# A change to a kernel

A Trainium2 kernel in raw Bass. Each change is traced through the code before it is run; then its result is given, and at the end why.

## The inputs

From the reference program:

~~~python
kernel_name = 'mk_recurrent_d2_jaxref_r4_040c70'
~~~

The reference program's inputs, by name, type and shape:

~~~text
L0_attn_x: float32 [1, 2048, 512]
L0_attn_Wk: float32 [512, 512]
L0_attn_Wv: float32 [512, 512]
L0_attn_Wr: float32 [512, 512]
L0_attn_Wo: float32 [512, 512]
L0_attn_tm_k: float32 [1, 1, 512]
L0_attn_tm_v: float32 [1, 1, 512]
L0_attn_tm_r: float32 [1, 1, 512]
L0_attn_time_decay: float32 [512]
L0_attn_time_first: float32 [512]
L0_attn_ln_g: float32 [512]
L0_attn_ln_b: float32 [512]
L0_ffn_gate_w: float32 [2, 512]
L0_ffn_w_gate: float32 [2, 2048, 512]
L0_ffn_w_up: float32 [2, 2048, 512]
L0_ffn_w_down: float32 [2, 512, 2048]
L1_attn_Wq_sem: float32 [512, 512]
L1_attn_Wk_sem: float32 [512, 128]
L1_attn_Wq_geo: float32 [512, 512]
L1_attn_Wk_geo: float32 [512, 128]
L1_attn_Wv: float32 [512, 256]
L1_attn_Wo: float32 [1024, 512]
L1_attn_logit_scale: float32 [16]
L1_ffn_shared_w1: float32 [2, 512, 352]
L1_ffn_shared_b1: float32 [2, 352]
L1_ffn_shared_w2: float32 [2, 352, 512]
L1_ffn_shared_b2: float32 [2, 512]
L1_ffn_routed_w1: float32 [16, 512, 352]
L1_ffn_routed_b1: float32 [16, 352]
L1_ffn_routed_w2: float32 [16, 352, 512]
L1_ffn_routed_b2: float32 [16, 512]
L1_ffn_centroids: float32 [16, 512]
L1_ffn_bias: float32 [16]
~~~

## The kernel

This version passes the check below. Parts that the changes do not touch are left out, as marked.

~~~python
from contextlib import ExitStack
import concourse.bass as bass
from concourse import mybir
F32 = mybir.dt.float32
F32R = mybir.dt.float32r
ALU = mybir.AluOpType
ACT = mybir.ActivationFunctionType
AX = mybir.AxisListType
P = 128
D = 512
KC = D // P
T = 2048
NT = T // P
TB = 4
BLK = T // TB
TPB = BLK // P
WCOLS = 3072
HI, LO = 0, 1
PASSES = [(HI, HI), (HI, LO), (LO, HI)]
def f32(ap):
    return ap.bitcast(F32)
class Pools:
    def __init__(self, nc, ctx, tag):
        self.nc, self.ctx, self.tag, self.sems = nc, ctx, tag, []
        ctx.callback(self.give_back)
    def sb(self, name, shape, dt=F32):
        return self.ctx.enter_context(self.nc.sbuf_tensor(f"{self.tag}_{name}", shape, dt))
    def ps(self, name, shape, dt=F32):
        return self.ctx.enter_context(self.nc.psum_tensor(f"{self.tag}_ps_{name}", shape, dt))
    def sem(self, name):
        self.sems.append(self.nc.alloc_semaphore(f"{self.tag}_{name}"))
        return self.sems[-1]
    def give_back(self):
        self.nc.clear_and_free_semaphores(self.sems)
        self.nc.all_engine_barrier()
class Chain:
    def __init__(self, eng, sem, base=0):
        self.eng, self.sem, self.n = eng, sem, base
    def __call__(self, ins):
        self.n = self.n + 1
        ins.then_inc(self.sem, 1)
        self.eng.wait_ge(self.sem, self.n)
def layernorm_stage(nc, tag, x_dram, ident_dram, keep, xT_dram=None):
    with ExitStack() as ctx:
        a = Pools(nc, ctx, tag)
        ident = a.sb("ident", [P, P])
        stats = a.sb("stats", [P, NT, 6])
        mv = a.sb("mv", [P, NT, 2])
        rstd = a.sb("rstd", [P, NT])
        eps = a.sb("eps", [P, 1])
        whole = [a.sb(f"whole{i}", [P, KC, BLK]) for i in range(2)] if xT_dram is not None else None
        banks = [a.ps(f"xT{i}", [P, KC, P]) for i in range(8)]
        s_wh = a.sem("whole_ready")
        s_st2 = [a.sem(f"whole_stored{i}") for i in range(2)]
        s_x = [a.sem(f"x_loaded{t}") for t in range(4)]
        s_id = a.sem("ident_loaded")
        s_eps = a.sem("eps_set")
# ... lines 58 to 64 stand in the diff
        s_lo = a.sem("lo_ready")
        block = ctx.enter_context(nc.Block())
        y, xn = keep.y, keep.xn
        @block.sync
        def _(sp):
            sp.dma_start(ident[:], ident_dram).then_inc(s_id, 16)
            for b in range(4):
                sp.dma_start(y[:, 4 * b:4 * b + 4, :], x_dram[512 * b:512 * b + 512, :]
                             .rearrange("(t p) d -> p t d", p=P)).then_inc(s_x[b], 16)
            if whole:
                for b in range(4):
                    sp.wait_ge(s_wh, 4 * b + 4)
# ... lines 77 to 117 stand in the diff
            for t in range(NT):
                pe.wait_ge(s_xn, t + 1)
                if t >= 8:
                    pe.wait_ge(s_lo, t - 7)
                for c in range(KC):
                    last = nc.tensor.transpose(banks[t % 8][:, c, :], y[:, t, c * P:(c + 1) * P], ident[:])
                last.then_inc(s_tr, 1)
def expert_stage(nc, tag, w_dram, groups, gated, gate_of, router, keep, finish):
    FC = 2 if gated else 3
    MATS = 2 if gated else 1
    NB = FC * MATS
    HID = FC * P
    DOWN = MATS * KC * HID
    steps = groups * TB
    with ExitStack() as ctx:
        a = Pools(nc, ctx, tag)
        raw = a.sb("raw", [P, WCOLS])
        w = [[a.sb(f"w{j}{'hl'[s]}", [P, WCOLS], F32R) for s in (HI, LO)] for j in range(2)]
        h = [[a.sb(f"h{j}{'hl'[s]}", [P, FC, BLK], F32R) for s in (HI, LO)] for j in range(2)]
        h32 = [a.sb(f"h32_{f}", [P, BLK]) for f in range(FC)]
        sil = [a.sb(f"silu{f}", [P, BLK]) for f in range(FC)] if gated else None
        hb = [a.ps(f"hid{b}", [P, BLK]) for b in range(NB)]
        yb = [a.ps(f"y{b}", [P, D]) for b in range(TPB)]
        s_raw = a.sem("raw_loaded")
        s_whi = a.sem("w_hi_ready")
        s_w = a.sem("w_ready")
        s_hid = a.sem("hidden_summed")
        s_sil = a.sem("silu_ready")
        s_h32 = a.sem("h32_ready")
        s_hhi = a.sem("h_hi_ready")
        s_h = a.sem("h_ready")
        s_y = a.sem("y_summed")
        s_yadd = a.sem("y_added")
        s_bias = a.sem("bias_ready")
        bias = None if gated else a.sb("bias_now", [P, 2, FC])
        env = router(a, yb, [*h32, *(sil or [])])
        fin = finish(a, s_yadd, (steps - TB) * TPB)
        block = ctx.enter_context(nc.Block())
        xn, y = keep.xn, keep.y
        def pairs(eng, body):
            body(0, True)
            with eng.Fori(1, groups // 2) as i:
                body(i, False)
        @block.sync
        def _(sp):
            env.sync(sp)
            def load(i, first):
                for j in range(2):
                    g = 2 * i + j
                    if not (first and j == 0):
                        sp.wait_ge(s_w, g)
                    sp.dma_start(raw[:], w_dram[g, :, :] if first else
                                 w_dram[bass.ds(g, 1), :, :].rearrange("g p n -> p (g n)")).then_inc(s_raw, 16)
            pairs(sp, load)
            fin.sync(sp)
        @block.gpsimd
        def _(pool):
            def weights_lo(g, j):
                pool.wait_ge(s_whi, g + 1)
                nc.gpsimd.tensor_tensor(w[j][LO][:], raw[:], f32(w[j][HI][:]), ALU.subtract).then_inc(s_w, 1)
            def hidden(i, first, last=False):
                for j in range(2):
                    for tb in range(TB):
                        k = (2 * i + j) * TB + tb
                        for f in range(FC):
                            pool.wait_ge(s_hhi, k * FC + f + 1)
                            nc.gpsimd.tensor_tensor(h[tb % 2][LO][:, f, :], h32[f][:], f32(h[tb % 2][HI][:, f, :]),
                                                    ALU.subtract).then_inc(s_h, 1)
                        if tb == 1 and j == 0:
                            weights_lo(2 * i + 1, 1)
                        if tb == 1 and j == 1 and not last:
                            weights_lo(2 * i + 2, 0)
            weights_lo(0, 0)
            hidden(0, True)
            with pool.Fori(1, groups // 2 - 1) as i:
                hidden(i, False)
            hidden(groups // 2 - 1, False, last=True)
        @block.scalar
        def _(act):
            def weights_hi(g, j, fresh):
                act.wait_ge(s_raw, 16 * g + 16)
                if not fresh:
                    act.wait_ge(s_y, TB * TPB * (g - 1))
                nc.scalar.copy(w[j][HI][:], raw[:]).then_inc(s_whi, 1)
            def hidden(i, first, last=False):
                for j in range(2):
                    g = 2 * i + j
                    if not gated:
                        src = env.b1[:, :, g] if first else env.b1[:, :, bass.ds(g, 1)].rearrange("p f g -> p (f g)")
                        nc.scalar.copy(bias[:, j, :], src).then_inc(s_bias, 1)
                    for tb in range(TB):
                        k = g * TB + tb
# ... lines 210 to 216 left out
                        else:
                            for f in range(FC):
# ... lines 219 to 223 left out
                                nc.scalar.activation(h32[f][:], hb[f][:], ACT.Relu, bias=bias[:, j, f:f + 1])\
                                  .then_inc(s_h32, 1)
                        for f in range(FC):
                            act.wait_ge(s_h32, k * FC + f + 1)
                            if f == 0 and not (first and j == 0 and tb < 2):
                                act.wait_ge(s_y, (k - 1) * TPB)
                            nc.scalar.copy(h[tb % 2][HI][:, f, :], h32[f][:]).then_inc(s_hhi, 1)
# ... lines 231 to 244 left out
        @block.vector
        def _(dve):
            env.vector(dve)
            def add_y(g, k, tb, dyn):
                for tt in range(TPB):
                    tile = tb * TPB + tt
                    dve.wait_ge(s_y, k * TPB + tt + 1)
                    gate = gate_of(env, g, tile, dyn)
                    nc.vector.scalar_tensor_tensor(y[:, tile, :], yb[tt][:], gate, y[:, tile, :],
                                                   ALU.mult, ALU.add).then_inc(s_yadd, 1)
            def work(i, first):
                for j in range(2):
                    for tb in range(TB):
                        g = 2 * i + j
                        k = g * TB + tb
                        if gated:
                            for f in range(FC):
                                dve.wait_ge(s_sil, k * FC + f + 1)
                                dve.wait_ge(s_hid, k * NB + 2 * f + 2)
                                if not (first and j == 0 and tb == 0):
                                    dve.wait_ge(s_h, (k - 1) * FC + f + 1)
                                nc.vector.tensor_tensor(h32[f][:], hb[2 * f + 1][:], sil[f][:],
                                                        ALU.mult).then_inc(s_h32, 1)
                        if first and j == 0 and tb == 0:
                            continue
                        add_y(g if tb else g - 1, k - 1, (tb - 1) % TB, not first)
            pairs(dve, work)
            add_y(groups - 1, steps - 1, TB - 1, False)
        @block.tensor
        def _(pe):
            env.tensor(pe)
            def hidden(j, tb, k, fresh):
                for f in range(FC):
                    for m in range(MATS):
                        b = f * MATS + m
                        if not fresh:
                            pe.wait_ge(s_h32, (k - 1) * FC + f + 1)
                        for c in range(KC):
                            col = (m * KC + c) * HID + f * P
                            for n, (p, q) in enumerate(PASSES):
                                last = nc.tensor.matmul(hb[b][:], w[j][p][:, col:col + P],
                                                        xn[q][:, c, tb * BLK:(tb + 1) * BLK],
                                                        start=(c == 0 and n == 0), stop=(c == KC - 1 and n == 2))
                        last.then_inc(s_hid, 1)
            def down(j, tb, k, fresh):
                pe.wait_ge(s_h, (k + 1) * FC)
                if fresh:
                    env.tensor_before_y(pe)
                for tt in range(TPB):
                    if not fresh:
                        pe.wait_ge(s_yadd, (k - 1) * TPB + tt + 1)
                    for f in range(FC):
                        for n, (p, q) in enumerate(PASSES):
                            last = nc.tensor.matmul(yb[tt][:], h[tb % 2][p][:, f, tt * P:(tt + 1) * P],
                                                    w[j][q][:, DOWN + f * D:DOWN + (f + 1) * D],
                                                    start=(f == 0 and n == 0), stop=(f == FC - 1 and n == 2))
                    last.then_inc(s_y, 1)
            def work(i, first):
                for j in range(2):
                    g = 2 * i + j
                    pe.wait_ge(s_w, g + 1)
                    for tb in range(TB):
                        k = g * TB + tb
                        fresh = first and j == 0
                        hidden(j, tb, k, fresh and tb == 0)
                        if fresh and tb == 0:
                            continue
                        down(j if tb else 1 - j, (tb - 1) % TB, k - 1, fresh and tb == 1)
            pairs(pe, work)
            down(1, TB - 1, steps - 1, False)
# ... lines 315 to 320 left out
def logits_tensor(nc, pe, keep, wt, s_wt, yb, lgT, s_lgT, ident, E, ps, s_lg):
    pe.wait_ge(s_wt, 1)
    for b in range(TB):
        for c in range(KC):
            for n, (p, q) in enumerate(PASSES):
                last = nc.tensor.matmul(yb[b][0:E, :], wt[p][:, c, :], keep.xn[q][:, c, b * BLK:(b + 1) * BLK],
                                        start=(c == 0 and n == 0), stop=(c == KC - 1 and n == 2))
        last.then_inc(s_lg, 1)
    pe.wait_ge(s_lgT, TB)
    for t in range(NT):
        last = nc.tensor.transpose(ps[:, t, :], lgT[t // TPB][:, t % TPB * P:(t % TPB + 1) * P], ident[0:E, 0:E])
    last.then_inc(s_lg, 1)
def top1_router(nc, gw_dram, ident_dram, groups, keep):
    E = 2
    def router(a, yb, free):
        env = Stage()
        raw = a.sb("gw_raw", [P, KC, E])
        gw = [a.sb(f"gw{'hl'[s]}", [P, KC, E], F32R) for s in (HI, LO)]
        lg = a.sb("logits", [P, NT, E])
        red = a.sb("red", [P, NT])
        pr = a.sb("probs", [P, E, NT])
        sel = a.sb("sel", [P, E, NT])
        env.gates = a.sb("gates", [P, groups, NT])
        ps = yb[0][:, 0:NT * E].rearrange("p (t e) -> p t e", e=E)
# ... lines 345 to 357 left out
        def vector(dve):
# ... lines 359 to 361 left out
            nc.vector.tensor_tensor(gw[LO][:], raw[:], f32(gw[HI][:]), ALU.subtract).then_inc(s_gw, 1)
            link(nc.vector.memset(keep.y[:], 0.0))
            dve.wait_ge(s_lg, TB + 1)
# ... lines 365 to 367 left out
            nc.vector.tensor_tensor(lg[:], lg[:], red[:].unsqueeze(2).to_broadcast([P, NT, E]),
                                    ALU.subtract).then_inc(s_d, 1)
            dve.wait_ge(s_e, 1)
            link(nc.vector.tensor_reduce(red[:], lg[:], AX.X, ALU.add))
            link(nc.vector.reciprocal(red[:], red[:]))
            link(nc.vector.tensor_tensor(pr[:].rearrange("p e t -> p t e"), lg[:],
                                         red[:].unsqueeze(2).to_broadcast([P, NT, E]), ALU.mult))
# ... lines 375 to 378 left out
            for e in range(E):
                link(nc.vector.tensor_copy(env.gates[:, e * half:(e + 1) * half, :],
                                           pr[:, e:e + 1, :].to_broadcast([P, half, NT])))
        def scalar(act):
            for b in range(TB):
                act.wait_ge(s_lg, b + 1)
                nc.scalar.copy(lgT[b], yb[b][0:E, :]).then_inc(s_lgT, 1)
# ... lines 386 to 393 left out
def silu_out(nc, out_dram, keep):
    def finish(a, s_yadd, y_before):
# ... lines 396 to 398 left out
        def scalar_block(act, b):
            for t in range(TPB * b, TPB * b + TPB):
                act.wait_ge(s_yadd, y_before + t + 1)
                nc.scalar.activation(keep.y[:, t, :], keep.y[:, t, :], ACT.Silu).then_inc(s_g, 1)
        def sync(sp):
            for b in range(TB):
                sp.wait_ge(s_g, TPB * (b + 1))
                sp.dma_start(out_dram[BLK * b:BLK * (b + 1), :].rearrange("(t p) d -> p t d", p=P),
                             keep.y[:, TPB * b:TPB * (b + 1), :]).then_inc(s_out, 16)
            sp.wait_ge(s_out, 16 * TB)
# ... lines 409 to 411 left out
def time_mix_stage(nc, w_dram, vec_dram, xT_dram, x_dram, g_dram, x1_dram):
# ... lines 413 to 415 left out
    with ExitStack() as ctx:
# ... lines 417 to 426 left out
        E = [a.sb(f"e{i}", [P, 4, BLK]) for i in range(2)]
# ... lines 428 to 431 left out
        rstd = a.sb("rstd", [P, BLK])
# ... lines 433 to 437 left out
        eps = a.sb("eps", [P, 1])
# ... lines 439 to 443 left out
        N = dict(k_sum=4, v_sum=4, r_sum=4, kv_read=8, r_gate=4, diff=1, mix_kv=8, mix_r=4, carry=1,
                 pp_scan=4, q=4, e2_arg=4, shifts=12, exps=4, f2v=4, scans=8, num=12, den=12, wkv=4,
                 mean_sum=1, centred=4, square=4, var_sum=1, std=1, rstd=1, normed=4, affine=4, gated=4,
                 s_sum=4, scaled=4, x1=4)
        S = {n: a.sem(n) for n in N}
        s_const = a.sem("vectors_loaded")
        s_w = a.sem("weights_loaded")
        s_x = a.sem("x_loaded")
# ... lines 452 to 455 left out
        block = ctx.enter_context(nc.Block())
# ... lines 457 to 462 left out
        def order(eng, load, diff, mix_kv, mix_r, kv, front, exps, back, mean, centre, variance, norm, output, gate):
# ... lines 464 to 503 left out
            with eng.Fori(1, TB - 1) as tb:
                steps(tb, True, True)
            steps(TB - 1, True, False)
            prev = waiter(eng, TB - 1)
            for step in (mean, centre, variance, norm):
                step(prev)
            output(prev, TB - 1)
        def nothing(*_):
            pass
        @block.sync
        def _(sp):
            sp.dma_start(vec[:], vec_dram).then_inc(s_const, 16)
            def load(tb):
                if isinstance(tb, int) and tb == 0:
                    sp.dma_start(x[:, :, 1:BLK + 1], xT_dram[:, :, 0:BLK]).then_inc(s_x, 16)
                    for m in range(4):
                        sp.dma_start(w[m][:], w_dram[m, :, :, :]).then_inc(s_w, 16)
                    return
                src = xT_dram[:, :, bass.ds(tb * BLK - 1, BLK + 1)] if not isinstance(tb, int) else \
                    xT_dram[:, :, tb * BLK - 1:(tb + 1) * BLK]
                waiter(sp, tb)("mix_r", 0)
                sp.dma_start(x[:], src).then_inc(s_x, 16)
            def output(wait, tb):
                def rows(t, tt):
                    row = (TPB * tb + tt) * P
                    return t[row:row + P, :] if isinstance(tb, int) else t[bass.ds(row, P), :]
                def fetch(tt):
                    if not (isinstance(tb, int) and tb == 0 and tt < 2):
                        sp.wait_ge(stored[tt % 2], 16 * (2 * tb + tt // 2))
                    sp.dma_start(g_in[tt % 2][:], rows(g_dram, tt)).then_inc(tiles_in[tt % 2], 16)
                    sp.dma_start(x_in[tt % 2][:], rows(x_dram, tt)).then_inc(tiles_in[tt % 2], 16)
                fetch(0)
                fetch(1)
                for tt in range(TPB):
                    wait("x1", tt + 1)
                    sp.dma_start(rows(x1_dram, tt), g_in[tt % 2][:]).then_inc(stored[tt % 2], 16)
                    if tt < 2:
                        fetch(tt + 2)
            order(sp, load, *[nothing] * 11, output, nothing)
            for i in range(2):
                sp.wait_ge(stored[i], 32 * TB)
        @block.gpsimd
        def _(pool):
            pool.wait_ge(s_zero, 5)
            def diff(wait, tb):
                pool.wait_ge(s_x, 16 * tb + 16)
                wait("mix_r", 0)
                nc.gpsimd.tensor_tensor(d[:], x[:, :, 1:BLK + 1], x[:, :, 0:BLK], ALU.subtract).then_inc(S["diff"], 1)
            def front(wait, tb, c):
                e = E[c % 2]
                pp = state[:, PP, c, :]
                wait("wkv", c - 1)
                wait("pp_scan", c + 1)
                nc.gpsimd.tensor_tensor(e[:, 0, :], pp[:, 0:BLK], pp[:, 1:BLK + 1], ALU.subtract)\
                  .then_inc(S["shifts"], 1)
                nc.gpsimd.tensor_tensor(e[:, 1, :], ks[c % 2][:], pp[:, 1:BLK + 1], ALU.subtract)\
                  .then_inc(S["shifts"], 1)
                wait("q", c + 1)
                nc.gpsimd.tensor_tensor(e[:, 2, :], pp[:, 0:BLK], q[c % 2][:], ALU.subtract).then_inc(S["shifts"], 1)
            def back(wait, c):
                e = E[c % 2]
                wait("exps", c + 1)
                wait("scans", 2 * c - 2)
                nc.gpsimd.tensor_tensor(f2v[c % 2][:], e[:, 1, :], vs[c % 2][:], ALU.mult).then_inc(S["f2v"], 1)
                wait("scans", 2 * c + 2)
                nc.gpsimd.tensor_tensor(e[:, 0, :], e[:, 2, :], state[:, AA, c, 0:BLK], ALU.mult).then_inc(S["num"], 1)
                nc.gpsimd.tensor_tensor(e[:, 1, :], e[:, 3, :], vs[c % 2][:], ALU.mult).then_inc(S["num"], 1)
                wait("num", 3 * c + 2)
                nc.gpsimd.tensor_tensor(e[:, 0, :], e[:, 0, :], e[:, 1, :], ALU.add).then_inc(S["num"], 1)
            def norm(wait):
                for c in range(KC):
                    wait("affine", c + 1)
                    nc.gpsimd.tensor_tensor(ln[:, c, :], ln[:, c, :], r[:, c, :], ALU.mult).then_inc(S["gated"], 1)
            order(pool, nothing, diff, nothing, nothing, nothing, front, nothing, back, nothing, nothing, nothing,
                  norm, nothing, nothing)
        @block.vector
        def _(dve):
            nc.vector.memset(mean_w[:], 1.0 / D).then_inc(s_zero, 1)
            nc.vector.memset(eps[:], 1e-5).then_inc(s_zero, 1)
# ... lines 583 to 607 left out
            def front(wait, tb, c):
# ... lines 609 to 619 left out
                nc.vector.scalar_tensor_tensor(E[c % 2][:, 3, :], k[:], vec[:, FIRST, c:c + 1], qq[:],
                                               ALU.add, ALU.subtract).then_inc(S["e2_arg"], 1)
            def back(wait, c):
# ... lines 623 to 635 left out
                nc.vector.reciprocal(qq[:], qq[:]).then_inc(S["den"], 1)
# ... lines 637 to 639 left out
            def centre(wait):
                wait("mean_sum", 1)
                for c in range(KC):
                    nc.vector.tensor_tensor(ln[:, c, :], wkv[:, c, :], mp[:], ALU.subtract).then_inc(S["centred"], 1)
            def norm(wait):
                wait("std", 1)
                nc.vector.reciprocal(rstd[:], rstd[:]).then_inc(S["rstd"], 1)
                wait("rstd", 1)
                for c in range(KC):
                    wait("square", c + 1)
                    nc.vector.tensor_tensor(ln[:, c, :], ln[:, c, :], rstd[:], ALU.mult).then_inc(S["normed"], 1)
            def output(wait, tb):
                for tt in range(TPB):
# ... lines 653 to 661 left out
        @block.scalar
        def _(act):
            act.wait_ge(s_const, 16)
            nc.scalar.activation(negew[:], vec[:, DECAY, :], ACT.Exp).then_inc(s_negew, 1)
            act.wait_ge(s_zero, 5)
            def kv(wait, tb, c):
                wait("num", 3 * c - 3)
                wait("e2_arg", c - 1)
                wait("k_sum", c + 1)
                nc.scalar.copy(ks[c % 2][:], kp[c % 2][:]).then_inc(S["kv_read"], 1)
                wait("v_sum", c + 1)
                nc.scalar.copy(vs[c % 2][:], vp[c % 2][:]).then_inc(S["kv_read"], 1)
            def exps(wait, c):
                wait("shifts", 3 * c + 3)
                wait("e2_arg", c + 1)
                nc.scalar.activation(E[c % 2][:], E[c % 2][:], ACT.Exp).then_inc(S["exps"], 1)
            def centre(wait):
                for c in range(KC):
                    wait("centred", c + 1)
                    nc.scalar.activation(sq[:, c, :], ln[:, c, :], ACT.Square).then_inc(S["square"], 1)
            def norm(wait):
                wait("var_sum", 1)
                nc.scalar.activation(rstd[:], qp[:], ACT.Sqrt, bias=eps[:]).then_inc(S["std"], 1)
                for c in range(KC):
                    wait("normed", c + 1)
                    nc.scalar.activation(ln[:, c, :], ln[:, c, :], ACT.Identity, bias=vec[:, LN_B, c:c + 1],
                                         scale=vec[:, LN_G, c:c + 1]).then_inc(S["affine"], 1)
            def gate(wait, before):
                wait("gated", 0)
                for c in range(KC):
                    wait("r_sum", c + 1)
                    nc.scalar.activation(r[:, c, :], ro[c % 2][:], ACT.Sigmoid).then_inc(S["r_gate"], 1)
            order(act, nothing, nothing, nothing, nothing, kv, nothing, exps, nothing, nothing, centre, nothing,
                  norm, nothing, gate)
        @block.tensor
        def _(pe):
# ... lines 698 to 721 left out
            def output(wait, tb):
                wait("gated", 4)
                for tt in range(TPB):
# ... lines 725 to 742 left out
def top4_router(nc, A, keep):
    E, SH, TOP = 16, 2, 4
    G = E + SH
    def router(a, yb, free):
        env = Stage()
        env.b1 = a.sb("b1", [P, 3, G])
        env.gates = a.sb("gates", [P, G, NT])
        ident = a.sb("ident", [P, P])
        raw = a.sb("cen_raw", [P, KC, E])
        cen = [a.sb(f"cen{'hl'[s]}", [P, KC, E], F32R) for s in (HI, LO)]
        bias = a.sb("bias", [P, E])
        lower = a.sb("lower", [P, E, E])
        sc = a.sb("scores", [P, NT, E])
        rank = a.sb("rank", [P, NT, E])
        red = a.sb("red", [P, NT])
        gt = a.sb("greater", [P, 4, E * E])
        eq = a.sb("equal", [P, 4, E * E])
        ps = yb[0][:, 0:NT * E].rearrange("p (t e) -> p t e", e=E)
# ... lines 761 to 767 left out
        def sync(sp):
            for dst, src in ((env.b1, A["moe_b1"]), (ident, A["ident"]),
                             (raw, A["moe_cen"]), (bias, A["moe_bias"]), (lower, A["moe_lower"])):
                sp.dma_start(dst[:], src).then_inc(s_in, 16)
        def vector(dve):
# ... lines 773 to 775 left out
            nc.vector.tensor_tensor(cen[LO][:], raw[:], f32(cen[HI][:]), ALU.subtract).then_inc(s_cen, 1)
            link(nc.vector.memset(env.gates[:, 0:SH, :], 1.0))
            dve.wait_ge(s_lg, TB + 1)
            nc.vector.tensor_tensor(sc[:], ps, bias[:].unsqueeze(1).to_broadcast([P, NT, E]), ALU.add)\
# ... lines 780 to 796 left out
            link(nc.vector.reciprocal(red[:], red[:]))
            link(nc.vector.tensor_tensor(env.gates[:, SH:G, :].rearrange("p e t -> p t e"), sc[:],
                                         red[:].unsqueeze(2).to_broadcast([P, NT, E]), ALU.mult))
        def scalar(act):
            act.wait_ge(s_in, 16 * 5)
            for b in range(TB):
# ... lines 803 to 814 left out
def attention_stage(nc, A, x1_dram, g_dram, out_dram, keep):
    PARTS = [(WK, WOUT), (WQ, WK), (WOUT, AW)]
    with ExitStack() as ctx:
        a = Pools(nc, ctx, "att")
        xn = keep.xn
        raw_kv = a.sb("raw_kv", [P, WOUT - WK])
        raw_q = a.sb("raw_q", [P, WK - WQ])
        w = [a.sb(f"w{'hl'[s]}", [P, AW], F32R) for s in (HI, LO)]
        s_acc = a.sb("s_acc", [P, NT, D])
        rope = [a.sb(f"rope{i}", [P, 2, BLK]) for i in range(2)]
        q32 = [a.sb(f"q32_{i}", [P, BLK]) for i in range(2)]
        qp = [[a.sb(f"q{i}{'hl'[s]}", [P, BLK], F32R) for s in (HI, LO)] for i in range(2)]
        t1 = [a.sb(f"t1_{i}", [P, BLK]) for i in range(2)]
        rot = [a.sb(f"rot{i}", [P, BLK]) for i in range(2)]
        qr = [a.sb(f"qr{'hl'[s]}", [P, 2, BLK], F32R) for s in (HI, LO)]
        sm = [a.sb(f"sm{i}", [P, TPB, 4, 32]) for i in range(2)]
        sw = a.sb("sw", [P, 2, 4, WIN])
        pT = [a.sb(f"pT{'hl'[s]}", [P, BLK], F32R) for s in (HI, LO)]
        pw = [a.sb(f"pw{'hl'[s]}", [P, 2, WIN], F32R) for s in (HI, LO)]
        oT = [a.sb(f"oT{'hl'[s]}", [P, 2, BLK], F32R) for s in (HI, LO)]
        kbd = [a.sb(f"kbd{'hl'[s]}", [P, 2, 32], F32R) for s in (HI, LO)]
        kwin = [a.sb(f"kwin{'hl'[s]}", [P, 2, WIN], F32R) for s in (HI, LO)]
        vbd = [a.sb(f"vbd{'hl'[s]}", [P, 2, 2, DV], F32R) for s in (HI, LO)]
        vwin = [a.sb(f"vwin{'hl'[s]}", [P, 2, 3, DV], F32R) for s in (HI, LO)]
        xbar = [a.sb(f"xbar{'hl'[s]}", [P, KC, 4, 32], F32R) for s in (HI, LO)]
# ... lines 840 to 843 left out
        madd = a.sb("madd", [P, NT, 32])
# ... lines 845 to 849 left out
        mx = a.sb("mx", [P, TPB * 4])
# ... lines 851 to 853 left out
        bS = a.ps("scores", [P, TPB, 2, 2, 32])
# ... lines 855 to 863 left out
        S = {n: a.sem(n) for n in N}
# ... lines 865 to 874 left out
        s_st = [a.sem(f"stored{i}") for i in range(2)]
        s_fin = a.sem("final_step")
        s_res = a.sem("result")
        block = ctx.enter_context(nc.Block())
# ... lines 879 to 893 left out
        def order(eng, weights, start, finish, values, mask, exps, probs, turn, attend, turn_win, attend_win, output):
            def boundary(now, last, g, g_last):
# ... lines 896 to 935 left out
                if last:
                    attend_win(last, 2)
                    attend_win(last, 3)
                    for tt in range(TPB):
# ... lines 940 to 968 left out
        def nothing(*_):
# ... lines 970 to 975 left out
        @block.sync
        def _(sp):
# ... lines 978 to 1006 left out
            for t in range(NT):
                if t == 0:
                    sp.wait_ge(S["s_add"], N["s_add"] * HKV)
                if t >= 2:
                    sp.wait_ge(s_st[t % 2], 16 * (t // 2))
# ... lines 1012 to 1015 left out
                if t >= 1:
                    sp.wait_ge(s_res, t)
                    sp.dma_start(out_dram[(t - 1) * P:t * P, :], s_acc[:, t - 1, :]).then_inc(s_st[(t - 1) % 2], 16)
            sp.wait_ge(s_res, NT)
            sp.dma_start(out_dram[(NT - 1) * P:NT * P, :], s_acc[:, NT - 1, :]).then_inc(s_st[1], 16)
            for i in range(2):
                sp.wait_ge(s_st[i], 16 * NT // 2)
        @block.gpsimd
        def _(pool):
            for m in (*kbd, *kwin, *vbd, *vwin):
                nc.gpsimd.memset(f32(m[:]), 0.0).then_inc(s_zero, 1)
            def weights(wait, g, part):
                c0, c1 = PARTS[part]
                wait("w_hi", part + 1)
                nc.gpsimd.tensor_tensor(w[LO][:, c0:c1], (raw_kv if part == 0 else raw_q)[:], f32(w[HI][:, c0:c1]),
                                        ALU.subtract).then_inc(S["w_lo"], 1)
            def start(wait, g, u):
                j = u % 2
                wait("q_hi", u + 1)
                nc.gpsimd.tensor_tensor(qp[j][LO][:], q32[j][:], f32(qp[j][HI][:]), ALU.subtract).then_inc(S["q_lo"], 1)
                i = slot_of(u)
                pool.wait_ge(s_rope[i % 2], 16 * (4 * g + i // 2 + 1))
                wait("rotated", u - 1)
                nc.gpsimd.tensor_tensor(t1[j][:], q32[j][:], rope[i % 2][:, 0, :], ALU.mult).then_inc(S["t1"], 1)
            def finish(wait, g, u):
                if u >= 4:
                    n = u - 4
                    wait("qr_hi", n + 1)
                    nc.gpsimd.tensor_tensor(qr[LO][:, n % 2, :], rot[u % 2][:], f32(qr[HI][:, n % 2, :]),
                                            ALU.subtract).then_inc(S["qr_lo"], 1)
            def exps(wait, tb):
                if tb == 0:
                    wait("exps", 1)
                    nc.gpsimd.tensor_tensor(sm[0][:, 0, :, :], sm[0][:, 0, :, :],
                                            extra[:].unsqueeze(1).to_broadcast([P, 4, 32]), ALU.add)\
                      .then_inc(S["m_fix"], 1)
            order(pool, weights, start, finish, nothing, nothing, exps, nothing, nothing, nothing, nothing, nothing,
                  nothing)
        @block.scalar
        def _(act):
# ... lines 1056 to 1059 left out
            nc.scalar.copy(perm[:], t1[0][:, 0:P]).then_inc(s_perm, 1)
            act.wait_ge(s_sc, 2)
            act.wait_ge(s_zero, 8)
            def weights(wait, g, part):
                c0, c1 = PARTS[part]
                if part == 0:
                    wait("q32", 0)
                    nc.scalar.copy(scale_now[:], scale[:, 2 * g:2 * g + 2] if isinstance(g, int) else
# ... lines 1068 to 1074 left out
                nc.scalar.copy(w[HI][:, c0:c1], (raw_kv if part == 0 else raw_q)[:]).then_inc(S["w_hi"], 1)
            def start(wait, g, u):
# ... lines 1077 to 1079 left out
                if u < 4:
                    nc.scalar.copy(q32[j][:], bA[j][:]).then_inc(S["q32"], 1)
# ... lines 1082 to 1088 left out
                nc.scalar.copy(qp[j][HI][:], q32[j][:]).then_inc(S["q_hi"], 1)
            def finish(wait, g, u):
                wait("rotated", u + 1)
                if u >= 4:
# ... lines 1093 to 1096 left out
                    nc.scalar.copy(qr[HI][:, n % 2, :], rot[u % 2][:]).then_inc(S["qr_hi"], 1)
                elif u == 3:
                    wait("win_s", 0)
                    for e in range(2):
                        rows = slice(64 * e, 64 * e + 64)
                        nc.scalar.copy(kwin[HI][rows, e, :], rot[1][rows, BLK - WIN:BLK]).then_inc(S["k_hi"], 1)
                    wait("kp_mean", 1)
                    for e in range(2):
                        rows = slice(64 * e, 64 * e + 64)
                        nc.scalar.copy(kbd[HI][rows, e, 0:NPOOL], kpool[rows, 0:NPOOL]).then_inc(S["k_hi"], 1)
            def values(wait):
                wait("v_sum", 1)
                for h in range(4):
                    rows = slice(32 * h, 32 * h + 32)
                    nc.scalar.copy(vbd[HI][rows, h // 2, h % 2, :], bT[rows, 0:DV]).then_inc(S["v_hi"], 1)
                for kt in range(2):
                    wait("v_sum", kt + 2)
                    nc.scalar.copy(vwin[HI][:, kt, 1, :], bO[kt][:, 0:DV]).then_inc(S["v_hi"], 1)
# ... lines 1115 to 1121 left out
            def turn(wait, tb):
                wait("pT_sum", tb + 1)
                nc.scalar.copy(pT[HI][:], bT[:]).then_inc(S["pT_hi"], 1)
            def attend(wait, tb, p):
# ... lines 1126 to 1131 left out
                nc.scalar.copy(oT[HI][:, p, :], bP[:]).then_inc(S["o_hi"], 1)
            def attend_win(wait, h):
                wait("win_T", h + 1)
                wait("win_pv", h)
                nc.scalar.copy(pw[HI][:].rearrange("p a n -> p (a n)"), bW[h % 2]).then_inc(S["win_hi"], 1)
# ... lines 1137 to 1139 left out
        @block.vector
        def _(dve):
            link = Chain(dve, s_xb)
            for s in (HI, LO):
                for c in range(KC):
                    nc.vector.tensor_reduce(pool_s[s][:, c, 0:NPOOL], f32(xn[s][:, c, 0:NPOOL * MBLK])
                                            .rearrange("p (b m) -> p b m", m=MBLK), AX.X, ALU.add)
                    link(nc.vector.tensor_reduce(pool_s[s][:, c, NPOOL:NPOOL + 1], f32(xn[s][:, c, T - WIN:T]),
# ... lines 1148 to 1154 left out
            for h in range(4):
                nc.vector.tensor_tensor(xbar[LO][:, :, h, :], pool_s[0], f32(xbar[HI][:, :, h, :]), ALU.subtract)\
# ... lines 1157 to 1161 left out
            def finish(wait, g, u):
# ... lines 1163 to 1184 left out
                if u == 3:
# ... lines 1186 to 1189 left out
                    for e in range(2):
                        rows = slice(64 * e, 64 * e + 64)
                        wait("k_hi", e + 1)
                        nc.vector.tensor_tensor(kwin[LO][rows, e, :], rot[1][rows, BLK - WIN:BLK],
                                                f32(kwin[HI][rows, e, :]), ALU.subtract).then_inc(S["k_lo"], 1)
                    for e in range(2):
                        rows = slice(64 * e, 64 * e + 64)
                        wait("k_hi", e + 3)
                        nc.vector.tensor_tensor(kbd[LO][rows, e, 0:NPOOL], kpool[rows, 0:NPOOL],
                                                f32(kbd[HI][rows, e, 0:NPOOL]), ALU.subtract).then_inc(S["k_lo"], 1)
            def values(wait):
                for h in range(4):
                    rows = slice(32 * h, 32 * h + 32)
                    wait("v_hi", h + 1)
                    nc.vector.tensor_tensor(vbd[LO][rows, h // 2, h % 2, :], bT[rows, 0:DV],
                                            f32(vbd[HI][rows, h // 2, h % 2, :]), ALU.subtract).then_inc(S["v_lo"], 1)
                for kt in range(2):
                    wait("v_hi", kt + 5)
                    nc.vector.tensor_tensor(vwin[LO][:, kt, 1, :], bO[kt][:, 0:DV], f32(vwin[HI][:, kt, 1, :]),
                                            ALU.subtract).then_inc(S["v_lo"], 1)
            def mask(wait, tb, more=True):
# ... lines 1211 to 1249 left out
                nc.vector.tensor_tensor(m[:], m[:], mx[:].rearrange("p (t h) -> p t h", h=4).unsqueeze(3)
                                        .to_broadcast([P, 4, 4, 32]), ALU.subtract).then_inc(S["shifted"], 1)
                if tb == 3:
                    for i in range(2):
                        nc.vector.tensor_tensor(sw[:, i], sw[:, i], mx[:, 8 + 4 * i:12 + 4 * i].unsqueeze(2)
                                                .to_broadcast([P, 4, WIN]), ALU.subtract).then_inc(S["win_sh"], 1)
            def probs(wait, tb):
# ... lines 1257 to 1272 left out
                nc.vector.reciprocal(mx[:], mx[:]).then_inc(S["inv"], 1)
# ... lines 1274 to 1280 left out
            def turn(wait, tb):
                wait("pT_hi", tb + 1)
                nc.vector.tensor_tensor(pT[LO][:], bT[:], f32(pT[HI][:]), ALU.subtract).then_inc(S["pT_lo"], 1)
            def attend(wait, tb, p):
                wait("o_hi", 2 * tb + p + 1)
                nc.vector.tensor_tensor(oT[LO][:, p, :], bP[:], f32(oT[HI][:, p, :]), ALU.subtract)\
                  .then_inc(S["o_lo"], 1)
            def attend_win(wait, h):
                wait("win_hi", h + 1)
                nc.vector.tensor_tensor(pw[LO][:].rearrange("p a n -> p (a n)"), bW[h % 2],
                                        f32(pw[HI][:]).rearrange("p a n -> p (a n)"), ALU.subtract)\
# ... lines 1292 to 1301 left out
            for t in range(NT):
# ... lines 1303 to 1307 left out
        @block.tensor
        def _(pe):
# ... lines 1310 to 1312 left out
            def start(wait, g, u):
# ... lines 1314 to 1322 left out
                cols = tb * BLK
                for c in range(KC):
                    col = (WK + c * P) if u < 4 else (WQ + c * 256 + (u - 4) % 2 * P)
                    for n, (p, q) in enumerate(PASSES):
                        last = nc.tensor.matmul(bA[j][:], w[p][:, col:col + P], xn[q][:, c, cols:cols + BLK],
                                                start=(c == 0 and n == 0), stop=(c == KC - 1 and n == 2))
                last.then_inc(S["q_sum"], 1)
            def finish(wait, g, u):
# ... lines 1331 to 1333 left out
                for s in (HI, LO):
                    last = nc.tensor.matmul(bB[:], perm[:], qp[j][s][:], start=(s == HI), stop=(s == LO))
                last.then_inc(S["swapped"], 1)
            def values(wait):
# ... lines 1338 to 1344 left out
                for kt in range(2):
                    wait("s_add", kt - 1)
                    k0 = T - WIN + kt * P
                    for c in range(KC):
                        for n, (p, q) in enumerate(PASSES):
                            last = nc.tensor.matmul(bO[kt][:, 0:DV], xn[p][:, c, k0:k0 + P],
# ... lines 1351 to 1353 left out
            def mask(wait, tb, more=True):
# ... lines 1355 to 1361 left out
                for tt in range(TPB):
# ... lines 1363 to 1382 left out
            def turn(wait, tb):
# ... lines 1384 to 1388 left out
                for tt in range(TPB):
# ... lines 1390 to 1444 left out
def program(nc, A, out):
    with ExitStack() as ctx:
# ... lines 1447 to 1450 left out
        def parts(c, tag):
            return [c.enter_context(nc.sbuf_tensor(f"{tag}{'hl'[s]}", [P, KC, T], F32R)) for s in (HI, LO)]
        with ExitStack() as c:
            keep.xn = parts(c, "xn0")
            keep.y = c.enter_context(nc.sbuf_tensor("y0", [P, NT, D], F32))
# ... lines 1456 to 1459 left out
        with ExitStack() as c:
            keep.xn = parts(c, "xn1")
            with ExitStack() as c2:
                keep.y = c2.enter_context(nc.sbuf_tensor("y1", [P, NT, D], F32))
# ... lines 1464 to 1467 left out
def kernel(**inp):
# ... lines 1469 to 1477 left out
    def chunks(wt, cols):
        k, m = wt.shape
        return wt.reshape(k // P, P, m // cols, cols).transpose(2, 1, 0, 3)
# ... lines 1481 to 1527 left out
    S = np.concatenate([zero, -sin, sin] * 2)
    give("att_rope", np.stack([C, S], axis=1).reshape(P, 2, TB, BLK).transpose(2, 0, 1, 3))
# ... lines 1530 to 1534 left out
    tok = np.arange(T).reshape(NT, P).T[:, :, None]
# ... lines 1536 to 1545 left out
~~~

## The check

Each version is built for the chip and then run in the instruction-level simulator with its race detector on. The run must end, and the outputs must be finite and agree with the reference within bounds. A version can fail by a data race, a semaphore race, a deadlock, NaN or inf, wrong values, a read of memory that it has not written, or a refusal by the build. The simulator fills memory that was never written with NaN and refuses most reads of bytes that still belong to an earlier tile. The race detector takes semaphore waits and drains, with what follows from them, as order. Queue order serves between TensorE's matmuls and transposes, except in the row-tile case below; on another engine it does not order a compute instruction's write after an earlier compute instruction's read, whatever the distance. It also counts as data races, when nothing orders them, two engines on one PSUM bank and 32-partition quadrant, reads included; two matmuls from different row tiles of one tiling mode into one bank and quadrant; and two Pool instructions in which different Q7 cores both read or both write the same 16 partitions, the cores being counted from each operand's start partition. A wait on an engine's compute instruction covers its earlier compute instructions. Most reads of SBUF or PSUM bytes last written under another tensor's name are refused, padding included.

## Change 1, to the kernel above

~~~diff
--- before.py
+++ after.py
@@ -58,7 +58,7 @@
         s_st = a.sem("stats_step")
         s_var = a.sem("var_ready")
         s_std = a.sem("std_ready")
-        s_n = a.sem("norm_step")
+        s_rstd = a.sem("rstd_ready")
         s_xn = a.sem("xn_ready")
         s_tr = a.sem("transposed")
         s_hi = a.sem("hi_ready")
@@ -77,41 +77,54 @@
                     sp.dma_start(xT_dram[:, :, b * BLK:(b + 1) * BLK], whole[b % 2][:]).then_inc(s_st2[b % 2], 16)
                 for i in range(2):
                     sp.wait_ge(s_st2[i], 32)
+        def low_parts(dve, b):
+            for t in range(TPB * b, TPB * b + TPB):
+                dve.wait_ge(s_hi, t + 1)
+                cols = slice(t * P, (t + 1) * P)
+                nc.vector.tensor_tensor(xn[LO][:, :, cols], banks[t % 8][:], f32(xn[HI][:, :, cols]),
+                                        ALU.subtract).then_inc(s_lo, 1)
         @block.vector
         def _(dve):
             nc.vector.memset(eps[:], 1e-5).then_inc(s_eps, 1)
+            for b in range(TB):
+                dve.wait_ge(s_x[b], 16)
+                for t in range(TPB * b, TPB * b + TPB):
+                    nc.vector.bn_stats(stats[:, t, :], y[:, t, :]).then_inc(s_st, 1)
+                for t in range(TPB * b, TPB * b + TPB):
+                    dve.wait_ge(s_st, t + 1)
+                    nc.vector.bn_aggr(mv[:, t, :], stats[:, t, :]).then_inc(s_var, 1)
+                dve.wait_ge(s_std, b + 1)
+                tiles = slice(TPB * b, TPB * b + TPB)
+                nc.vector.reciprocal(rstd[:, tiles], rstd[:, tiles]).then_inc(s_rstd, 1)
+                if b:
+                    low_parts(dve, b - 1)
+            low_parts(dve, TB - 1)
+        @block.gpsimd
+        def _(pool):
             for t in range(NT):
-                if t % 4 == 0:
-                    dve.wait_ge(s_x[t // 4], 16)
-                nc.vector.bn_stats(stats[:, t, :], y[:, t, :]).then_inc(s_st, 1)
-            for t in range(NT):
-                dve.wait_ge(s_st, t + 1)
-                nc.vector.bn_aggr(mv[:, t, :], stats[:, t, :]).then_inc(s_var, 1)
-            dve.wait_ge(s_std, 1)
-            nc.vector.reciprocal(rstd[:], rstd[:]).then_inc(s_n, 1)
-            dve.wait_ge(s_n, 1)
-            for t in range(NT):
-                nc.vector.tensor_scalar(y[:, t, :], y[:, t, :], mv[:, t, 0:1], rstd[:, t:t + 1],
+                if t % TPB == 0:
+                    pool.wait_ge(s_rstd, t // TPB + 1)
+                nc.gpsimd.tensor_scalar(y[:, t, :], y[:, t, :], mv[:, t, 0:1], rstd[:, t:t + 1],
                                         ALU.subtract, ALU.mult).then_inc(s_xn, 1)
-            for t in range(NT):
-                dve.wait_ge(s_hi, t + 1)
-                cols = slice(t * P, (t + 1) * P)
-                if whole:
-                    b = t // 4
-                    if b >= 2:
-                        dve.wait_ge(s_st2[b % 2], 16)
-                    nc.vector.tensor_copy(whole[b % 2][:, :, (t % 4) * P:(t % 4 + 1) * P],
-                                          banks[t % 8][:]).then_inc(s_wh, 1)
-                nc.vector.tensor_tensor(xn[LO][:, :, cols], banks[t % 8][:], f32(xn[HI][:, :, cols]),
-                                        ALU.subtract).then_inc(s_lo, 1)
         @block.scalar
         def _(act):
+            def std(b):
+                tiles = slice(TPB * b, TPB * b + TPB)
+                act.wait_ge(s_var, TPB * b + TPB)
+                nc.scalar.activation(rstd[:, tiles], mv[:, tiles, 1], ACT.Sqrt, bias=eps[:]).then_inc(s_std, 1)
             act.wait_ge(s_eps, 1)
-            act.wait_ge(s_var, NT)
-            nc.scalar.activation(rstd[:], mv[:, :, 1], ACT.Sqrt, bias=eps[:]).then_inc(s_std, 1)
-            for t in range(NT):
-                act.wait_ge(s_tr, t + 1)
-                nc.scalar.copy(xn[HI][:, :, t * P:(t + 1) * P], banks[t % 8][:]).then_inc(s_hi, 1)
+            std(0)
+            for b in range(TB):
+                if b + 1 < TB:
+                    std(b + 1)
+                for t in range(TPB * b, TPB * b + TPB):
+                    act.wait_ge(s_tr, t + 1)
+                    if whole:
+                        if b >= 2 and t % TPB == 0:
+                            act.wait_ge(s_st2[b % 2], 16)
+                        nc.scalar.copy(whole[b % 2][:, :, (t % TPB) * P:(t % TPB + 1) * P],
+                                       banks[t % 8][:]).then_inc(s_wh, 1)
+                    nc.scalar.copy(xn[HI][:, :, t * P:(t + 1) * P], banks[t % 8][:]).then_inc(s_hi, 1)
         @block.tensor
         def _(pe):
             pe.wait_ge(s_id, 16)
~~~

### Trace

1. The hunks, in order.
   - Semaphores: `s_n` goes, `s_rstd` comes.
   - `low_parts(dve, b)`: reads `banks[t % 8]` and `xn[HI]`, writes `xn[LO]`, increments `s_lo`.
   - Vector block: `bn_stats`, `bn_aggr` and `reciprocal` now run per block of four tiles. The normalisation and the `whole` copy leave this engine.
   - New gpsimd block: `tensor_scalar` in place on `y[:, t, :]`, reading `mv` and `rstd`, incrementing `s_xn`.
   - Scalar block: `std(b)` per block into `rstd[:, tiles]`, and the `whole` copy with its wait on `s_st2`, before the HI copy.

2. Names. `s_n` was read only in the removed `dve.wait_ge(s_n, 1)` and the old reciprocal. The stage's whole body is visible between the printed lines and the diff, and no `s_n` remains. The shapes agree: `TPB` is 4, `NT` is 16, `TB` is 4, so `tiles` is 0:4, 4:8, 8:12, 12:16. `mv[:, tiles, 1]` and `rstd[:, tiles]` are both [128, 4]. No buffer is added.

3. Statistics on Vector. For b=0 the wait is `s_x[0]` at 16, then four `bn_stats` bring `s_st` to 4. `bn_aggr` for t waits for `s_st` at t+1, which matters because the Trainium skill's Vector page says that the drain does not make a same-engine read-after-write safe. For b=2 the counts run 9 to 12, and for b=3 13 to 16. Increments come from one engine in order, so each threshold names one producer.

4. Does the removed `dve.wait_ge(s_n, 1)` leave a reader of `rstd` unguarded? Its reader has moved to Pool, which executes `pool.wait_ge(s_rstd, t // TPB + 1)` at t=0, 4, 8, 12, hence 1, 2, 3, 4. Reciprocal b takes `s_rstd` to b+1. A wait on Vector's instruction covers its earlier ones, so `bn_aggr`'s write of `mv` and `bn_stats`'s read of `y` are also ordered before Pool's write. The DMA into `y` is ordered through Vector's wait on `s_x[b]`. Tiles of block b+1, which Vector may be reading then, are other bytes of `y`. That suspicion closes.

5. Is the Pool operation legal? Input, output and both [P, 1] scalars are SBUF fp32, and no PSUM is touched, which the Trainium skill's GPSIMD page prohibits. Both scalars share a dtype. The Trainium skill does not list `tensor_scalar` among Pool's operations by name, though it speaks of ordinary elementwise work there. Every operand starts at partition 0 and spans 128, so core k works on its own 16 partitions throughout. No Pool instruction reads what another Pool instruction wrote: successive t touch disjoint slices of `y`, and `mv` and `rstd` come from elsewhere.

6. `rstd` between Scalar and Vector. `std(b)` waits for `s_var` at 4, 8, 12, 16, writes its own four columns and increments `s_std`. Vector waits for `s_std` at b+1, then inverts the same columns in place. Pool can be reading columns 0:4 while `std(1)` writes its own four; the column ranges are disjoint. `eps` is covered by the single `act.wait_ge(s_eps, 1)`. The earlier bytes of `mv` are not rewritten.

7. Could the interleaving close a cycle? By hand:
   - Scalar issues `std(0)`, then `std(1)` before any tile. Vector finishes block 0, gets `s_std` 1, sets `s_rstd` 1, finishes block 1's statistics with `s_var` 8, gets `s_std` 2 and sets `s_rstd` 2.
   - Vector then enters `low_parts(0)`, waiting for `s_hi` 1 to 4. Those need `s_tr` 1 to 4, from TensorE after `s_xn` 1 to 4, from Pool after `s_rstd` 1. All are available.
   - Scalar at b=1 issues `std(2)`, needing `s_var` 12. Vector reaches that after `low_parts(0)`, which needs only tiles 0 to 3, already issued by Scalar.
   - At b=2 Scalar issues `std(3)`, needing `s_var` 16. Vector gets there after `low_parts(1)`, which needs `s_hi` 8, already issued.
   - TensorE at t=8 waits for `s_lo` at 1, from `low_parts(0)`; at t=15 for 8, from `low_parts(1)`. Vector reaches both before needing `s_hi` 9.
   - After `s_std` 4, Vector runs `low_parts(2)` and `low_parts(3)` with `s_hi` 9 to 16.

   There is no cycle among the engines.

8. Does the SP queue close one through `whole`? SP stores block b after `s_wh` reaches 4b+4. Scalar waits for `s_st2[0]` at 16 before tile 8 and `s_st2[1]` at 16 before tile 12. Store 0 needs only `s_wh` 4 and store 1 only 8, both issued before those waits. The waited 16 is that buffer's only outstanding increment: store 2 cannot start until Scalar has passed tile 8. An early partial count from a second DMA therefore cannot satisfy it. The guard stands once per block, and tiles 9 to 11 follow it on the same queue.

9. PSUM banks. Each [128, 4, 128] fp32 bank is 2 KiB, so eight tensors fill eight banks. For bank 0: TensorE's transpose of tile 0, Scalar's `whole` copy and HI copy after `s_tr` 1, then Vector's subtract after `s_hi` 1. The `s_hi` increment is on the HI copy, which follows the `whole` copy on Scalar, so the wait covers both reads. TensorE rewrites bank 0 at t=8 after `s_lo` 1, which comes after all of them. The old order had Vector make both later reads; the new split is still serial. Could Vector's read meet Scalar in one bank? Scalar's next visit to bank 0 is tile 8, after `s_tr` 9, which follows `s_lo` 1. No.

10. TensorE's reading of `y`. `pe.wait_ge(s_xn, t + 1)` now counts Pool completions, issued in t order, and Pool completes when all eight cores have landed their writes. The transposed tile is therefore the normalised one. Values are as before: (y − mean)·rstd, an fp32 copy into `whole`, and HI plus remainder.

11. End of stage. `s_rstd` reaches 4 and Pool waits for 4; `s_std` 4, `s_var` 16, `s_hi` 16 and `s_xn` 16 all have final waits. The last increments of `s_lo`, 9 to 16, have no waiter inside the stage; clearing follows the Block's exit, and the change does not alter that count or its engine. If `whole` is None, `s_wh` and `s_st2` stay unused on both sides.

12. Weighed: every moved read has a wait that reaches its producer, and the hand-run schedule ends. The riskiest new access is Pool's in-place write of `y[:, t, :]` with pointer scalars, closed by `pool.wait_ge(s_rstd, t // TPB + 1)`. A small residue remains over a builder limit on that Pool form. The forecast is a pass.

Verdict before the run: it passes the check (chance of passing: 88 in 100).

### Result

The version passed the check.

## Why change 1 passed

A near version failed with a data race:

~~~text
PsumBankConflict: PSUM bank conflict (core 0): DVE READ(ln0_ps_xT0) and the earlier Activation READ(ln0_ps_xT0) both use PSUM bank 0, partitions 0-31, and nothing orders them: the earlier instruction is Activation instruction #4 and engine DVE is only synchronized with Activation instructions through #3.
Prior Instruction I-193 : ACT TensorCopy out=[dt.float32@ln0_whole0_set:[[2048, 128], [512, 4], [1, 128]]] in=[dt.float32@ln0_ps_xT0_set:[[512, 128], [1, 512]]]  update:S[ln0_whole_ready]++1
[cut]
~~~

From that version to this one:

~~~diff
--- before.py
+++ after.py
@@ -120,5 +120,4 @@
                 for t in range(TPB * b, TPB * b + TPB):
                     act.wait_ge(s_tr, t + 1)
-                    nc.scalar.copy(xn[HI][:, :, t * P:(t + 1) * P], banks[t % 8][:]).then_inc(s_hi, 1)
                     if whole:
                         if b >= 2 and t % TPB == 0:
@@ -126,4 +125,5 @@
                         nc.scalar.copy(whole[b % 2][:, :, (t % TPB) * P:(t % TPB + 1) * P],
                                        banks[t % 8][:]).then_inc(s_wh, 1)
+                    nc.scalar.copy(xn[HI][:, :, t * P:(t + 1) * P], banks[t % 8][:]).then_inc(s_hi, 1)
         @block.tensor
         def _(pe):
@@ -133,6 +133,4 @@
                 if t >= 8:
                     pe.wait_ge(s_lo, t - 7)
-                    if whole:
-                        pe.wait_ge(s_wh, t - 7)
                 for c in range(KC):
                     last = nc.tensor.transpose(banks[t % 8][:, c, :], y[:, t, c * P:(c + 1) * P], ident[:])
~~~

The tightest place is the handover of `banks[t % 8]`. Scalar now reads each bank twice, for `whole` and for `xn[HI]`, and Vector then reads it in `low_parts` after only `dve.wait_ge(s_hi, t + 1)`. That wait protects both Scalar reads because the copy carrying `.then_inc(s_hi, 1)` is issued after the `whole` copy, and, by the check's rule, a wait on an engine's compute instruction covers its earlier compute instructions. TensorE's rewrite at t=8 inherits the same order through `pe.wait_ge(s_lo, t - 7)`.

In the near version the HI copy came first. `s_hi` then covered Scalar only through that copy, while the `whole` copy, which updates `ln0_whole_ready`, came after it. The message shows exactly this: Vector is synchronized with Activation instructions through #3, and the `whole` copy is #4. Both read `ln0_ps_xT0` in bank 0, and the check counts two reads as a conflict.

The extra `pe.wait_ge(s_wh, t - 7)` there guarded only TensorE's rewrite, so it did not order Vector's read. With the copies reordered it is no longer needed.

The deciding rule comes from the check; the PSUM page agrees, reporting read-against-read collisions on one bank and quadrant.

The trace in hindsight. The forecast was right. Step 9 decided it: "the `s_hi` increment is on the HI copy, which follows the `whole` copy on Scalar, so the wait covers both reads", and it asked whether Vector's read could meet Scalar's in one bank. Recounted: `s_lo` 1 at t=8 and 8 at t=15, `s_var` 4 to 16, and `s_st2` 16 before tiles 8 and 12 all agree with the code. Step 5 left Pool's `tensor_scalar` partly open, since the skill does not name it; the result settles that the build and the simulator accept that form, and a chip run is not run. The hand-run schedule in steps 7 and 8 agrees with a run that ended.

To carry over. When a second read of a PSUM bank moves to the engine that signals the next reader, check that the signalling increment sits on the last of that engine's reads of the bank and quadrant that the next reader uses, or on a later compute instruction, or that another wait covers those reads, because a wait covers only that instruction and the ones before it.
